# A change to a kernel

A Trainium2 kernel in Tile. Each change is traced through the code before it is run; then its result is given, and at the end why.

## The inputs

From the reference program:

~~~python
kernel_name = 'mk_macaron_d1_jaxref_r8_473f1d'
~~~

The reference program's inputs, by name, type and shape:

~~~text
L0_attn_x: float32 [8, 512, 128]
L0_attn_Wq: float32 [128, 1024]
L0_attn_Wk: float32 [128, 1024]
L0_attn_Wv: float32 [128, 1024]
L0_attn_Wb: float32 [128, 8]
L0_attn_Wa: float32 [128, 8]
L0_attn_Wo: float32 [1024, 128]
L0_attn_ln1_w: float32 [128]
L0_attn_ln1_b: float32 [128]
L0_attn_ln2_w: float32 [128]
L0_attn_ln2_b: float32 [128]
L0_attn_W1: float32 [128, 512]
L0_attn_b1: float32 [512]
L0_attn_W2: float32 [512, 128]
L0_attn_b2: float32 [128]
L0_ffn_w1_w: float32 [512, 128]
L0_ffn_w1_s: float32 [512]
L0_ffn_w2_w: float32 [512, 128]
L0_ffn_w2_s: float32 [512]
L0_ffn_h1_w: float32 [512, 512]
L0_ffn_h1_s: float32 [512]
L0_ffn_h2_w: float32 [512, 512]
L0_ffn_h2_s: float32 [512]
L0_ffn_w3_w: float32 [128, 512]
L0_ffn_w3_s: float32 [128]
~~~

## The kernel

This version passes the check below. Parts that the changes do not touch are left out, as marked.

~~~python
from contextlib import ExitStack
import concourse.bass as bass
import concourse.tile as tile
from concourse import mybir
from concourse.masks import make_identity
from concourse._compat import with_exitstack
F32 = mybir.dt.float32
F16 = mybir.dt.float16
I32 = mybir.dt.int32
AF = mybir.ActivationFunctionType
ALU = mybir.AluOpType
PSUM = bass.MemoryType.PSUM
DRAM = bass.MemoryType.DRAM
P = 128
NB, T, D = 8, 512, 128
V_S1, V_S2, V_H1, V_H2, V_L1W, V_L1B, V_L2W, V_L2B, V_B1 = 0, 4, 8, 12, 16, 17, 18, 19, 20
NVEC = 24
WS = 256.0
HS = 16.0
MD = 4 * (32 * P + 32)
QS = {}
NDB = 3
KN = dict(qsq="act", ksq="act", rs="dve", qg="pool", gp="fp16", fhi="pool", flo="dve", npe=False, ype=False)
BF_FAST = dict(n=2, bp=2, qk=6, a=3, bcB=2, gam=2, kT=1, L=2, kTh=3, kTl=3, v=2, N=1, Zt=2, Za=2, R16=2, Y0=2, r16=1,
               LT=1, Db=2, Dt=2, Dm=2, DT=1, Dtmp=1, Y=2, S=3, zs=1, PT=8, Lh=8, Ll=8, Kt=6, kg=6, qg=6, gc=6, Z=4,
               fx=2, ft=2, fh=8, fl=8, small=2, dr=3)
BF_GEN = dict(BF_FAST)
PSB = dict(F=3, L0=1, L1=1, B=2, T=1)
TCARGS = {"schedule_with_timeline_sim": True}
class Ctx:
    pass
def bc4(ap):
    return ap.unsqueeze(2).to_broadcast([P, 4, P])
def flat(t):
    return t.rearrange("p a b -> p (a b)")
class Kern:
    def __init__(self, nc, tc, ctx, A, C, fast):
        self.nc, self.tc, self.A, self.C, self.fast = nc, tc, A, C, fast
        self.BF = BF_FAST if fast else BF_GEN
        ent = ctx.enter_context
        sfx = "f" if fast else "g"
        self.wp = wp = ent(tc.tile_pool(name="wp" + sfx, bufs=1))
        self.small = ent(tc.tile_pool(name="sm" + sfx, bufs=self.BF["small"]))
        self.pp = ent(tc.tile_pool(name="pp" + sfx, bufs=1, space=PSUM))
        self.dp = ent(tc.tile_pool(name="dp" + sfx, bufs=1, space=DRAM))
        self.x1d = [self.dp.tile([T, D], F32, tag=f"x1d{b}", name=f"x1d{b}") for b in range(NB)]
        self.zd = [self.dp.tile([T, D], F32, tag=f"zd{b}", name=f"zd{b}") for b in range(NB)]
        self.z2d = [self.dp.tile([T, D], F32, tag=f"z2d{b}", name=f"z2d{b}") for b in range(NB)]
        self.pk = ent(tc.tile_pool(name="pk" + sfx, bufs=1))
        self.group, self.before, self.F = None, [], {}
    def act(self, out, src, func, **kw):
        ins = self.nc.scalar.activation(out, src, func, **kw).ins
        if func != self.group:
            self.group, self.before, self.now = func, getattr(self, "now", []), []
        self.now.append(ins)
        for i in self.before:
            self.tc.add_manual_dep(ins, i.name, mybir.DependencyInfo(mybir.DependencyClass.NoSync, mybir.DependencyReason.DATA),
                                   reason="one table at a time")
    def q(self, n):
        return getattr(self.nc, QS.get(n, "sync"))
    def t32(self, tag, name=None, shape=None):
        return self.pk.tile(shape or [P, 4, P], F32, tag=tag, name=name or tag, bufs=self.BF[tag])
    def t16(self, tag, name=None, shape=None):
        return self.pk.tile(shape or [P, 4, P], F16, tag=tag, name=name or tag, bufs=self.BF[tag])
    def ps(self, kind, name, shape=None):
        return self.pp.tile(shape or [P, 4, P], F32, tag="p" + kind, name=name, bufs=PSB[kind])
    def split16(self, src, hi, lo, scale, ehi, elo):
        nc = self.nc
        if ehi is nc.scalar:
            nc.scalar.activation(hi, src, AF.Copy, scale=scale)
        else:
            ehi.tensor_scalar(hi, src, scale, 0.0, ALU.mult, ALU.add)
        if scale == 1.0:
            elo.tensor_tensor(lo, src, hi, ALU.subtract)
        else:
            nc.vector.scalar_tensor_tensor(lo, src, scale, hi, ALU.mult, ALU.subtract)
    def load_ffn(self, names):
        nc, A = self.nc, self.A
        for n in names:
            w = 2048 if n in ("h1", "h2") else 512
            t = self.wp.tile([P, w], F16 if self.fast else F32, tag="F" + n, name="F" + n)
# ... lines 82 to 91 left out
    def load_attn(self):
        nc, A = self.nc, self.A
        def pair(n, w):
            hi = self.wp.tile([P, w], F16, tag=n + "h", name=n + "h")
            lo = self.wp.tile([P, w], F16, tag=n + "l", name=n + "l")
            for i in range(0, w, 512):
                st = self.t32("PT", "stage", [P, 512])
                if n == "W2":
                    nc.sync.dma_start(st.rearrange("p (k o) -> p k o", k=4), A[n].rearrange("(k p) o -> p k o", p=P))
                else:
                    nc.sync.dma_start(st, A[n][:, i : i + 512])
                self.split16(st, hi[:, i : i + 512], lo[:, i : i + 512], WS, nc.scalar, nc.vector)
            return hi, lo
        wst = self.wp.tile([P, 40], F32, tag="wst", name="wst")
        nc.gpsimd.memset(wst, 0.0)
        nc.sync.dma_start(wst[:, 0:8], A["Wb"])
        nc.sync.dma_start(wst[:, 32:40], A["Wa"])
        gh = self.wp.tile([P, 40], F16, tag="Wgh", name="Wgh")
        gl = self.wp.tile([P, 40], F16, tag="Wgl", name="Wgl")
        self.split16(wst, gh, gl, WS, nc.scalar, nc.vector)
        self.Wg = (gh, gl)
        self.Wk, self.Wq, self.Wv = pair("Wk", 1024), pair("Wq", 1024), pair("Wv", 1024)
        self.Wo = self.wp.tile([P, 8, P], F32, tag="Wo", name="Wo")
        nc.sync.dma_start(self.Wo, A["Wo"].rearrange("(h v) d -> v h d", v=P))
        self.A1 = pair("W1", 512)
        self.A2 = tuple(t.rearrange("p (k o) -> p k o", k=4) for t in pair("W2", 512))
        zero = self.wp.tile([P, MD // P], F16, tag="zero", name="zero")
        nc.gpsimd.memset(zero, 0.0)
        self.dd = []
        for i in range(NDB):
            d = [self.dp.tile([16, MD], F16, tag=f"dd{i}{k}", name=f"dd{i}{k}") for k in range(2)]
            for t in d:
                nc.sync.dma_start(t.rearrange("g (s t) -> s g t", s=P), zero.unsqueeze(1).to_broadcast([P, 16, MD // P]))
            self.dd.append(d)
    def load_vec(self):
        nc, A, vec = self.nc, self.A, self.C.vec
        hs = HS if self.fast else 1.0
        self.sc = self.wp.tile([P, 12], F32, tag="sc", name="sc")
        nc.vector.tensor_scalar(self.sc[:, 0:4], vec[:, V_S2 : V_S2 + 4], hs, None, ALU.mult)
        nc.vector.tensor_scalar(self.sc[:, 4:12], vec[:, V_H1 : V_H1 + 8], 1.0 / hs, None, ALU.mult)
        self.w3b = self.wp.tile([P, P], F32, tag="w3b", name="w3b")
        nc.sync.dma_start(self.w3b, A["rows"][0:1, :].to_broadcast([P, P]))
        nc.vector.tensor_scalar(self.w3b, self.w3b, 0.5 / hs, None, ALU.mult)
        self.b2b = self.wp.tile([P, P], F32, tag="b2b", name="b2b")
        nc.sync.dma_start(self.b2b, A["rows"][1:2, :].to_broadcast([P, P]))
    def mm(self, ps, terms):
        seq = []
        for (wh, wl), (xh, xl) in terms:
            seq.append((wh, xh))
            if xl is not None:
                seq.append((wh, xl))
            if wl is not None:
                seq.append((wl, xh))
        for i, (w, x) in enumerate(seq):
            self.nc.tensor.matmul(ps, w, x, start=(i == 0), stop=(i == len(seq) - 1))
    def rsqrt(self, out, var, n, eps, tag, pool_eng):
        nc, small = self.nc, self.small
        h = small.tile([P, n], F32, tag=tag + "h", name="rs_h")
        u = small.tile([P, n], F32, tag=tag + "u", name="rs_u")
        y = small.tile([P, n], F32, tag=tag + "y", name="rs_y")
        nc.vector.tensor_scalar(h, var, 0.5, 0.5 * eps, ALU.mult, ALU.add)
        yield
        magic = float(0x5F3759DF - (1 << 22))
        nc.vector.tensor_scalar(y.bitcast(I32), h.bitcast(I32), -0.5, magic, ALU.mult, ALU.add)
        yield
        for it in range(3):
            o = out if it == 2 else y
            if pool_eng:
                nc.gpsimd.tensor_tensor(u, y, y, ALU.mult)
                nc.gpsimd.tensor_tensor(u, u, h, ALU.mult)
                nc.gpsimd.tensor_scalar(u, u, -1.0, 1.5, ALU.mult, ALU.add)
                nc.gpsimd.tensor_tensor(o, u, y, ALU.mult)
            else:
                nc.vector.tensor_tensor(u, y, y, ALU.mult)
                yield
                nc.vector.scalar_tensor_tensor(u, u, -1.0, h, ALU.mult, ALU.mult)
                yield
                nc.vector.scalar_tensor_tensor(o, u, 1.5, y, ALU.add, ALU.mult)
            yield
    def layernorm(self, src, dst):
        nc, small = self.nc, self.small
        st = small.tile([P, 4, 6], F32, tag="ln_st", name="ln_st")
        mv = small.tile([P, 4, 2], F32, tag="ln_mv", name="ln_mv")
        for c in range(4):
            nc.vector.bn_stats(st[:, c, :], src[:, c, :])
        yield
        for c in range(4):
            nc.vector.bn_aggr(mv[:, c, :], st[:, c, :])
        yield
        rs = small.tile([P, 4], F32, tag="ln_rs", name="ln_rs")
        yield from self.rsqrt(rs, mv[:, :, 1], 4, 1e-5, "ln", False)
        for c in range(4):
            nc.gpsimd.tensor_scalar(dst[:, c, :], src[:, c, :], mv[:, c, 0:1], rs[:, c : c + 1], ALU.subtract, ALU.mult)
        yield
    def tok(self, d):
        return d.rearrange("(c p) d -> p c d", p=P)
    def to_T(self, z, kind):
        p = self.ps(kind, "zT")
        for c in range(4):
            self.nc.tensor.transpose(p[:, c, :], z[:, c, :], self.C.ident)
        return flat(p)
    def split(self, f, dst, n, scale):
        nc = self.nc
        for _ in range(n):
            src = f.act.pop(0)
            if not self.fast:
                dst.append((src,))
                yield
                continue
            hi, lo = self.t16("fh", shape=[P, 512]), self.t16("fl", shape=[P, 512])
            if KN["fhi"] == "act":
                nc.scalar.activation(hi, src, AF.Copy, scale=scale)
            else:
                nc.gpsimd.tensor_scalar(hi, src, scale, 0.0, ALU.mult, ALU.add)
            dst.append((hi, lo))
            yield
            if KN["flo"] == "pool" and scale == 1.0:
                nc.gpsimd.tensor_tensor(lo, src, hi, ALU.subtract)
            elif scale == 1.0:
                nc.vector.tensor_tensor(lo, src, hi, ALU.subtract)
            else:
                nc.vector.scalar_tensor_tensor(lo, src, scale, hi, ALU.mult, ALU.subtract)
            yield
    def f_T(self, f):
        f.ps.append(self.to_T(f.z, "F"))
        yield
    def f_T_act(self, f):
        p = f.ps.pop(0)
        if self.fast:
            zh, zl = self.t16("fh", "fzh", [P, 512]), self.t16("fl", "fzl", [P, 512])
            f.zT = (zh, zl)
            self.nc.scalar.copy(zh, p)
            yield
            self.nc.vector.tensor_tensor(zl, p, zh, ALU.subtract)
        else:
            z32 = self.hid32()
            f.zT = (z32,)
            self.nc.scalar.copy(z32, p)
        yield
    def hid32(self):
        return self.t32("ft" if self.fast else "fh", "hf", [P, 512])
    def f_gate(self, f):
        for j in range(4):
            fs = slice(j * P, (j + 1) * P)
            pa, pb = flat(self.ps("F", "pa")), flat(self.ps("F", "pb"))
            f.ps.append((pa, pb))
            for w, pp in ((self.F["w1"], pa), (self.F["w2"], pb)):
                for i, x in enumerate(f.zT):
                    self.nc.tensor.matmul(pp, w[:, fs], x, start=(i == 0), stop=(i == len(f.zT) - 1))
            yield
    def f_gate_act(self, f):
        nc = self.nc
        for j in range(4):
            pa, pb = f.ps.pop(0)
            si = self.t32("ft", "si", [P, 512])
            self.act(si, pa, AF.Silu, scale=self.C.vec[:, V_S1 + j : V_S1 + j + 1])
            yield
            hf = self.hid32()
            f.act.append(hf)
            nc.vector.scalar_tensor_tensor(hf, pb, self.sc[:, j : j + 1], si, ALU.mult, ALU.mult)
            yield
    def f_h(self, f, l):
        w, hs = self.F[("h1", "h2")[l]], f.lay[l]
        for j in range(4):
            pa = flat(self.ps("F", "pa"))
            f.ps.append(pa)
            for k in range(4):
                for i, x in enumerate(hs[k]):
                    self.nc.tensor.matmul(pa, w[:, k, j * P : (j + 1) * P], x, start=(k == 0 and i == 0),
                                          stop=(k == 3 and i == len(hs[k]) - 1))
                yield
    def f_h_act(self, f, l):
        for j in range(4):
            hf = self.hid32()
            f.act.append(hf)
            o = 4 + 4 * l + j
            self.act(hf, f.ps.pop(0), AF.Gelu, scale=self.sc[:, o : o + 1])
            yield
    def f_o(self, f):
        hs = f.lay[2]
        po = self.ps("F", "po")
        f.ps.append(po)
        for c in range(4):
            for k in range(4):
                for i, x in enumerate(hs[k]):
                    self.nc.tensor.matmul(po[:, c, :], x[:, c * P : (c + 1) * P], self.F["w3"][:, k, :],
                                          start=(k == 0 and i == 0), stop=(k == 3 and i == len(hs[k]) - 1))
            yield
    def f_o_act(self, f):
        nc = self.nc
        tmp = self.t32("ft", "fo")
        nc.vector.tensor_tensor(tmp, f.ps.pop(0), self.w3b.unsqueeze(1).to_broadcast([P, 4, P]), ALU.mult)
        yield
        nc.gpsimd.tensor_tensor(f.x, f.x, tmp, ALU.add)
        self.q("o").dma_start(self.tok(f.dst), f.x)
        yield
    def f_ln(self, f):
        f.z = self.t32("a", "fz")
        yield from self.layernorm(f.x, f.z)
    def f1_ln(self, f):
        f.x = self.t32("fx", "x")
        f.dst = self.x1d[f.b]
        self.nc.sync.dma_start(f.x, self.tok(self.A["x"][f.b]))
        yield
        yield from self.f_ln(f)
    def f2_ln(self, f):
        nc, b = self.nc, f.b
        f.dst = self.A["out"][b]
        z2 = self.t32("a", "z2f")
        nc.sync.dma_start(z2, self.tok(self.z2d[b]))
        x1 = f.x = self.t32("fx", "x1f")
        nc.sync.dma_start(x1, self.tok(self.x1d[b]))
        yield
        f.n = self.t32("a", "n2")
        yield from self.layernorm(z2, f.n)
        nc.gpsimd.tensor_tensor(x1, x1, z2, ALU.add)
        nc.gpsimd.tensor_tensor(x1, x1, self.b2b.unsqueeze(1).to_broadcast([P, 4, P]), ALU.add)
        yield
    def f2_w(self, f):
        f.ps.append(self.to_T(f.n, "F"))
        yield
        for j in range(4):
            pa = flat(self.ps("F", "pa"))
            f.ps.append(pa)
            self.mm(pa, [(sl(self.A1, ALL, slice(j * P, (j + 1) * P)), f.n16)])
            yield
        po = self.ps("F", "po")
        f.ps.append(po)
        for c in range(4):
            self.mm(po[:, c, :], [(sl(f.w[k], ALL, slice(c * P, (c + 1) * P)), sl(self.A2, ALL, k, ALL)) for k in range(4)])
            yield
    def f2_w_act(self, f):
        nc, vec = self.nc, self.C.vec
        nT = self.t32("ft", "nT", [P, 512])
        nc.scalar.activation(nT, f.ps.pop(0), AF.Identity, bias=vec[:, V_L2B : V_L2B + 1], scale=vec[:, V_L2W : V_L2W + 1])
        f.act.append(nT)
        yield
        for j in range(4):
            hf = self.t32("ft", "hf", [P, 512])
            f.act.append(hf)
            self.act(hf, f.ps.pop(0), AF.Gelu, bias=vec[:, V_B1 + j : V_B1 + j + 1], scale=1.0 / WS)
            yield
        nc.vector.scalar_tensor_tensor(f.x, f.ps.pop(0), 1.0 / (WS * HS), f.x, ALU.mult, ALU.add)
        yield
    def f2_w_split(self, f):
        nc = self.nc
        nT = f.act.pop(0)
        nh, nl = self.t16("fh", "n2h", [P, 512]), self.t16("fl", "n2l", [P, 512])
        f.n16 = (nh, nl)
        nc.gpsimd.tensor_scalar(nh, nT, 1.0, 0.0, ALU.mult, ALU.add)
        yield
        nc.vector.tensor_tensor(nl, nT, nh, ALU.subtract)
        yield
        yield from self.split(f, f.w, 4, HS)
    def stage_A1(self, S):
        nc = self.nc
        b = S.b
        x1 = self.t32("a", "x1")
        nc.sync.dma_start(x1, self.tok(self.x1d[b]))
        yield
        z = self.t32("a", "z")
        yield from self.layernorm(x1, z)
        self.q("zd").dma_start(self.tok(self.zd[b]), z)
        yield
        S.n32 = self.t32("a", "n")
        yield from self.layernorm(z, S.n32)
    def stage_A2(self, S):
        nc, C, vec = self.nc, self.C, self.C.vec
        p = self.to_T(S.n32, "B")
        yield
        nT = self.t32("a", "nT", [P, 512])
        nc.scalar.activation(nT, p, AF.Identity, bias=vec[:, V_L1B : V_L1B + 1], scale=vec[:, V_L1W : V_L1W + 1])
        nhl = self.t16("n", "nhl", [P, 2, 512])
        nh, nl = nhl[:, 0], nhl[:, 1]
        S.n = (nh, nl)
        yield
        self.split16(nT, nh, nl, 1.0, nc.gpsimd, nc.gpsimd)
        yield
        pl = self.ps("B", "pl", [40, 512])
        self.mm(pl, [(self.Wg, S.n)])
        yield
        sg = self.t32("a", "sg", [40, 4, P])
        nc.scalar.activation(flat(sg), pl, AF.Tanh, scale=0.5 / WS)
        yield
        nc.vector.tensor_scalar(sg, sg, 0.5, 0.5, ALU.mult, ALU.add)
        yield
        az = self.t32("a", "az", [40, 4, P])
        g = self.t32("a", "g", [40, 4, P])
        R = slice(32, 40)
        nc.vector.memset(g[R], 0.0)
        nc.vector.tensor_copy(az[R], sg[R])
        nc.vector.tensor_copy(g[R, :, 0:1], sg[R, :, 0:1])
        nc.vector.memset(az[R, :, 0:1], 0.0)
        nc.vector.tensor_tensor_scan(flat(g[R]), flat(az[R]), flat(g[R]), 0.0, ALU.mult, ALU.add)
        dt = lambda n, sh, dt: self.dp.tile(sh, dt, tag=n, name=n, bufs=self.BF["dr"])
        S.azd = dt("azd", [4, 8, P], F32)
        S.gd = dt("gd", [4, 8, P], F32)
        self.q("az").dma_start(S.azd.rearrange("c h t -> h c t"), az[R])
        self.q("az").dma_start(S.gd.rearrange("c h t -> h c t"), g[R])
        yield
        pbt = self.ps("B", "pbt", [P, 4, 8])
        for c in range(4):
            nc.tensor.transpose(pbt[:, c, :], sg[0:8, c, :], C.ident[0:8, 0:8])
        yield
        S.bp = self.t32("bp", shape=[P, 4, 8])
        nc.vector.tensor_copy(S.bp, pbt)
        S.ld = [dt("ld", [16, MD], F16) for _ in range(2)]
        yield
    def proj(self, S, c, hg, W):
        ps = flat(self.ps("F", "pproj"))
        ts = slice(c * P, (c + 1) * P)
        hs = slice(hg * 512, (hg + 1) * 512)
        seq = [(S.n[0], W[0]), (S.n[0], W[1]), (S.n[1], W[0])]
        for i, (n, w) in enumerate(seq):
            self.nc.tensor.matmul(ps, n[:, ts], w[:, hs], start=(i == 0), stop=(i == 2))
        return ps
    def stage_B1(self, S, c, hg):
        raw = S.raw[c, hg] = []
        for W in (self.Wk, self.Wq):
            ps = self.proj(S, c, hg, W)
            yield
            s = self.t32("qk")
            raw.append(s)
            self.act(flat(s), ps, AF.Silu, scale=1.0 / WS)
            yield
    def stage_B1n(self, S, c):
        nc, small = self.nc, self.small
        raw = S.raw[c, 0] + S.raw[c, 1]
        ss = small.tile([P, 4, 4], F32, tag="ss", name="ss")
        rn = small.tile([P, 4, 4], F32, tag="rn", name="rn")
        for j in range(4):
            for h in range(4):
                junk = small.tile([P, P], F16, tag="junk", name="junk", bufs=1)
                acc = ss[:, j, h : h + 1]
                s = raw[j][:, h, :]
                if KN["ksq" if j % 2 == 0 else "qsq"] == "act":
                    nc.scalar.activation(junk, s, AF.Square, accum_out=acc)
                else:
                    nc.vector.tensor_tensor_reduce(junk, s, s, 1.0, 0.0, ALU.mult, ALU.add, acc)
                if h % 2 == 1:
                    yield
        yield from self.rsqrt(flat(rn), flat(ss), 16, 1e-6, "l2", KN["rs"] == "pool")
        for j in range(4):
            nc.gpsimd.tensor_tensor(raw[j], raw[j], bc4(rn[:, j, :]), ALU.mult)
            yield
    def heads_T(self, src, kind):
        ps = self.ps(kind, "pkT")
        for h in range(4):
            self.nc.tensor.transpose(ps[:, h, :], src[:, h, :], self.C.ident)
        return ps
# ... lines 442 to 455 left out
    def prod_T(self, ps, x, y):
        for h in range(4):
            self.mm(ps[:, h, :], [(sl(x, ALL, h, ALL), sl(y, ALL, h, ALL))])
            if h % 2 == 1:
                yield
    def stage_B2k(self, S, c, hg, kind="B"):
        nc = self.nc
        G = S.G[c, hg]
# ... lines 464 to 473 left out
        ps = self.heads_T(kn, kind)
# ... lines 475 to 501 left out
    def stage_B2q(self, S, c, hg, kind="B"):
        nc = self.nc
        G = S.G[c, hg]
        kn, qn = S.raw[c, hg]
        ps = self.heads_T(qn, kind)
# ... lines 507 to 522 left out
        if c < 3:
            G.Kt = self.t32("Kt")
            nc.gpsimd.tensor_tensor(G.Kt, kn, G.gam[:, :, 127:128].to_broadcast([P, 4, P]), ALU.mult)
            yield
        G.PT = self.t32("PT")
        nc.vector.tensor_tensor(G.PT, pP, G.gam, ALU.mult)
        yield
        G.Ll = self.t16("Ll")
        nc.gpsimd.tensor_tensor(G.Ll, G.L, G.Lh, ALU.subtract)
        yield
    def stage_I(self, S, p):
        nc = self.nc
        S.dd[p] = dd = self.dd[(2 * S.b + p) % NDB]
        LT = self.t16("LT", shape=[P, 32, 32])
        for h in range(2):
            nc.sync.dma_start(LT[64 * h : 64 * h + 64], diag(S.ld[p], 0, 32, 0, 32))
        yield
        Dm = self.t16("Dm", shape=[P, 32, 16])
        nc.gpsimd.memset(Dm, 0.0)
        for h in range(2):
            nc.gpsimd.memset(flat(Dm)[64 * h : 64 * h + 64, 256 * h : 256 * h + 256 : 17], 1.0)
        yield
        for s in range(31):
            m, j = 31 - s, min(s + 1, 16)
            tv = self.t16("Dtmp", shape=[P, 256])[:, 0 : m * j].rearrange("p (a b) -> p a b", b=j)
            nc.vector.tensor_tensor(
                tv,
                LT[:, s, s + 1 : 32].unsqueeze(2).to_broadcast([P, m, j]),
                Dm[:, s : s + 1, 0:j].to_broadcast([P, m, j]),
                ALU.mult,
            )
            yield
            nc.vector.tensor_tensor(Dm[:, s + 1 : 32, 0:j], Dm[:, s + 1 : 32, 0:j], tv, ALU.subtract)
            yield
        DT = self.t16("DT", shape=[P, 16, 32])
        nc.vector.tensor_copy(DT, Dm.rearrange("p s t -> p t s"))
        for h in range(2):
            ps = slice(64 * h, 64 * h + 64)
            self.q("dd").dma_start(diag(dd[0], 0, 32, 16 * h, 16 * h + 16), Dm[ps])
            self.q("dd").dma_start(diag(dd[1], 16 * h, 16 * h + 16, 0, 32), DT[ps])
        yield
    def stage_T(self, S, c, hg):
        nc, C = self.nc, self.C
        G = S.G[c, hg]
        Db, Dt = self.t16("Db"), self.t16("Dt")
        g0 = c % 2 * 8 + hg * 4
        for k, t in enumerate((Db, Dt)):
            nc.sync.dma_start(t, full(S.dd[c // 2][k][g0 : g0 + 4]))
        yield
        pm = self.ps("T", "pm")
        for h in range(4):
            nc.tensor.matmul(pm[:, h, :], G.Lh[:, h, :], Db[:, h, :], start=True, stop=not KN["npe"])
            if KN["npe"]:
                nc.tensor.matmul(pm[:, h, :], C.id16, C.nid16, start=False, stop=True)
        yield
        N = self.t16("N")
# ... lines 579 to 584 left out
        for it in range(3):
            pz = self.ps("T", "pz")
            for h in range(4):
                nc.tensor.matmul(pz[:, h, :], N[:, h, :], U[:, h, :], start=True, stop=True)
            yield
            if it > 0:
                an = self.t16("Za")
                nc.vector.tensor_tensor(an, acc, U, ALU.subtract if it == 1 else ALU.add)
                acc = an
                yield
            if it < 2:
                U = self.t16("Zt")
                nc.scalar.copy(U, pz)
            else:
                G.Z = self.t16("Z")
                nc.vector.tensor_tensor(G.Z, acc, pz, ALU.subtract)
            yield
    def stage_V(self, S, c):
        nc = self.nc
        for hg in range(2):
            ps = self.proj(S, c, hg, self.Wv)
            yield
            v = self.t32("v")
            S.G[c, hg].v = v
            self.act(flat(v), ps, AF.Silu, scale=1.0 / WS)
            yield
    def stage_L(self, S, c, hg):
        nc, C = self.nc, self.C
        G = S.G[c, hg]
        h0 = hg * 4
        S0 = S.St.get(hg)
        if c > 0:
            pr = self.ps(f"L{hg}", "pr")
            for h in range(4):
                nc.tensor.matmul(pr[:, h, :], G.kg[:, h, :], S0[:, h, :], start=True, stop=True)
            yield
        v = G.v
        if c > 0:
            nc.vector.tensor_tensor(v, v, pr, ALU.subtract)
            yield
        R16 = self.t16("R16")
        nc.scalar.copy(R16, v)
        yield
        py = self.ps(f"L{hg}", "py")
# ... lines 629 to 644 left out
            nc.tensor.matmul(pc[:, h, :], G.Z[:, h, :], r16[:, h, :], start=True, stop=not KN["ype"])
# ... lines 646 to 668 left out
    def stage_O(self, S, c, hg):
        nc = self.nc
        G = S.G[c, hg]
        h0 = hg * 4
        po = self.ps(f"L{hg}", "poT")
# ... lines 674 to 691 left out
        if hg == 1:
            self.q("z2").dma_start(self.z2d[S.b][cs, :], S.z2[c])
        yield
def full(d):
    return d[:, 0 : P * P].rearrange("g (s t) -> s g t", t=P)
def diag(d, r0, r1, c0, c1):
    blk = d.rearrange("g (i x) -> g i x", i=4)[:, :, 0 : 32 * P].rearrange("g i (s t) -> g i s t", t=P)
    return blk[:, :, r0:r1, c0:c1]
def sl(pair, *idx):
    return tuple(None if p is None else p[idx] for p in pair)
ALL = slice(None)
def run_all(*gens):
    for g in gens:
        for _ in g:
            pass
def chain(*gens):
    for g in gens:
        yield from g
def program(k):
    St = []
    for b in range(NB):
        S = Ctx()
        S.b = b
        S.f1, S.f2 = Ctx(), Ctx()
        for f in (S.f1, S.f2):
            f.b, f.ps, f.act, f.w, f.lay = b, [], [], [], ([], [], [])
        S.G = {(c, hg): Ctx() for c in range(4) for hg in range(2)}
        S.raw, S.St, S.z2, S.dd = {}, {}, {}, {}
        St.append(S)
    def both(stage, S, c):
        for hg in range(2):
            run_all(stage(S, c, hg))
    def gate(f):
        run_all(k.f_T(f), k.f_T_act(f))
        pipe(k.f_gate(f), 1, k.f_gate_act(f), 2, k.split(f, f.lay[0], 4, 1.0))
    def hid(f, l):
        pipe(k.f_h(f, l), 4, k.f_h_act(f, l), 1, k.split(f, f.lay[l + 1], 4, HS))
    def last(f):
        run_all(k.f_o(f), k.f_o_act(f))
    def f2w(f):
        pe, ac, sp = k.f2_w(f), k.f2_w_act(f), k.f2_w_split(f)
        for g, n in ((pe, 1), (ac, 1), (sp, 2)):
            take(g, n)
        for _ in range(4):
            for g, n in ((pe, 1), (ac, 1), (sp, 2)):
                take(g, n)
        run_all(pe, ac, sp)
    def at(b):
        return St[b] if 0 <= b < NB else None
    def step(b, c):
        S, S1, S2, S3, R = at(b), at(b + 1), at(b + 2), at(b + 3), at(b - 1)
        if S:
            run_all(k.stage_V(S, c))
        if S1:
            both(k.stage_B1, S1, c)
        f = {0: S2 and S2.f1, 2: R and R.f2}.get(c)
        if f:
            gate(f)
        if S1:
            run_all(k.stage_B1n(S1, c))
        Sq, cq = (S1, c - 1) if c else (S, 3)
        if Sq:
            for hg in range(2):
                run_all(k.stage_B2k(Sq, cq, hg), k.stage_B2q(Sq, cq, hg))
            if cq % 2:
                run_all(k.stage_I(Sq, cq // 2))
        if S:
            run_all(k.stage_L(S, c, 0), k.stage_L(S, c, 1), k.stage_O(S, c, 0), k.stage_O(S, c, 1))
        St_, ct = (S, c + 1) if c < 3 else (S1, 0)
        if St_:
            both(k.stage_T, St_, ct)
        if c == 0:
            if R:
                run_all(k.f2_ln(R.f2))
            if S2:
                hid(S2.f1, 0)
        if c == 1:
            if S2:
                hid(S2.f1, 1)
                last(S2.f1)
            if R:
                f2w(R.f2)
                run_all(k.f_ln(R.f2))
        if c == 2:
            if R:
                hid(R.f2, 0)
            if S2:
                run_all(k.stage_A1(S2), k.stage_A2(S2))
        if c == 3:
            if R:
                hid(R.f2, 1)
                last(R.f2)
            if S3:
                run_all(k.f1_ln(S3.f1))
    f = St[0].f1
    g = k.f1_ln(f)
    take(g, 1)
    k.load_ffn(("w1", "w2"))
    run_all(g)
    k.load_vec()
    gate(f)
    k.load_ffn(("h1", "h2", "w3"))
    hid(f, 0)
    hid(f, 1)
    last(f)
    k.load_attn()
    run_all(k.stage_A1(St[0]), k.stage_A2(St[0]))
    if NB > 1:
        run_all(k.f1_ln(St[1].f1))
    for b in range(-1, NB + 1):
        for c in range(4):
            step(b, c)
def take(g, n):
    for _ in range(n):
        next(g, None)
def pipe(a, n, b, m, c):
    for _ in range(4):
        take(a, n)
        take(b, m)
        take(c, 2)
    run_all(a, b, c)
@with_exitstack
def macaron_kernel(ctx: ExitStack, tc: tile.TileContext, A):
    nc = tc.nc
    C = Ctx()
    const = ctx.enter_context(tc.tile_pool(name="const", bufs=1))
    C.ident = const.tile([P, P], F32, tag="ident", name="ident")
    make_identity(nc, C.ident)
    if KN["npe"] or KN["ype"]:
        C.id16 = const.tile([P, P], F16, tag="id16", name="id16")
        nc.vector.tensor_copy(C.id16, C.ident)
    if KN["npe"]:
        C.nid16 = const.tile([P, P], F16, tag="nid16", name="nid16")
        nc.vector.tensor_scalar(C.nid16, C.ident, -1.0, None, ALU.mult)
    C.vec = const.tile([P, NVEC], F32, tag="vec", name="vec")
# ... lines 827 to 842 left out
def kernel(**inputs):
# ... lines 844 to 847 left out
    arrays, A = {}, {}
    for k, v in layout(inputs).items():
        arrays["in_" + k] = v
        A[k] = nc.dram_tensor("in_" + k, v.shape, mybir.dt.from_np(v.dtype), kind="ExternalInput").ap()
    A["out"] = nc.dram_tensor("out_0", (NB, T, D), F32, kind="ExternalOutput").ap()
# ... lines 853 to 857 left out
~~~

## The check

Each version is built for the chip and then run in the instruction-level simulator with its race detector on. The run must end, and the outputs must be finite and agree with the reference within bounds. A version can fail by a data race, a semaphore race, a deadlock, NaN or inf, wrong values, a read of memory that it has not written, or a refusal by the build. The simulator fills memory that was never written with NaN and refuses most reads of bytes that still belong to an earlier tile. Tile gives a tile its slot at its first write; tiles of one tag take their slots in the order in which the code first writes them, while other ready work may be reordered; a deadlock over slots is found when the kernel is built.

## Change 1, to the kernel above

~~~diff
--- before.py
+++ after.py
@@ -27,6 +27,13 @@
 BF_GEN = dict(BF_FAST)
 PSB = dict(F=3, L0=1, L1=1, B=2, T=1)
 TCARGS = {"schedule_with_timeline_sim": True}
+TAIL = (2, 2)
+LAG = True
+PH = dict(f1_ln=(4, 3), f1_g=(3, 0), f1_h=(3, 0), f1_o=(3, 1), A1=(2, 2), A2=(2, 2),
+          f2_ln=(-1, 0), f2_w=(-1, 1), f2_g=(-1, 2), f2_h=(-1, 2), f2_o=(-1, 3))
+SILU = ("f1_g", "f2_g")
+GELU = ("f2_ln", "f1_h", "f1_o", "f2_w", "f2_h", "A1", "A2", "f2_o", "f1_ln")
+PRO = (("f1_ln", 1), ("A1", 0), ("f1_g", 1), ("A2", 0), ("f1_h", 1), ("f1_o", 1), ("f1_ln", 2))
 class Ctx:
     pass
 def bc4(ap):
@@ -146,9 +153,7 @@
             self.nc.tensor.matmul(ps, w, x, start=(i == 0), stop=(i == len(seq) - 1))
     def rsqrt(self, out, var, n, eps, tag, pool_eng):
         nc, small = self.nc, self.small
-        h = small.tile([P, n], F32, tag=tag + "h", name="rs_h")
-        u = small.tile([P, n], F32, tag=tag + "u", name="rs_u")
-        y = small.tile([P, n], F32, tag=tag + "y", name="rs_y")
+        h, u, y = (small.tile([P, 4 if tag == "ln" else n], F32, tag=tag + x, name="rs_" + x)[:, 0:n] for x in "huy")
         nc.vector.tensor_scalar(h, var, 0.5, 0.5 * eps, ALU.mult, ALU.add)
         yield
         magic = float(0x5F3759DF - (1 << 22))
@@ -168,28 +173,38 @@
                 yield
                 nc.vector.scalar_tensor_tensor(o, u, 1.5, y, ALU.add, ALU.mult)
             yield
-    def layernorm(self, src, dst):
+    def layernorm(self, src, dst, eng=None):
         nc, small = self.nc, self.small
+        n = src.shape[1]
         st = small.tile([P, 4, 6], F32, tag="ln_st", name="ln_st")
         mv = small.tile([P, 4, 2], F32, tag="ln_mv", name="ln_mv")
-        for c in range(4):
+        for c in range(n):
             nc.vector.bn_stats(st[:, c, :], src[:, c, :])
         yield
-        for c in range(4):
+        for c in range(n):
             nc.vector.bn_aggr(mv[:, c, :], st[:, c, :])
         yield
         rs = small.tile([P, 4], F32, tag="ln_rs", name="ln_rs")
-        yield from self.rsqrt(rs, mv[:, :, 1], 4, 1e-5, "ln", False)
-        for c in range(4):
-            nc.gpsimd.tensor_scalar(dst[:, c, :], src[:, c, :], mv[:, c, 0:1], rs[:, c : c + 1], ALU.subtract, ALU.mult)
-        yield
-    def tok(self, d):
-        return d.rearrange("(c p) d -> p c d", p=P)
+        yield from self.rsqrt(rs[:, 0:n], mv[:, 0:n, 1], n, 1e-5, "ln", False)
+        for c in range(n):
+            (eng or nc.gpsimd).tensor_scalar(dst[:, c, :], src[:, c, :], mv[:, c, 0:1], rs[:, c : c + 1], ALU.subtract, ALU.mult)
+        yield
+    def tok(self, d, c0=0, n=4):
+        return d[c0 * P : (c0 + n) * P, :].rearrange("(c p) d -> p c d", p=P)
     def to_T(self, z, kind):
         p = self.ps(kind, "zT")
-        for c in range(4):
+        n = z.shape[1]
+        for c in range(n):
             self.nc.tensor.transpose(p[:, c, :], z[:, c, :], self.C.ident)
-        return flat(p)
+        return flat(p)[:, 0 : n * P]
+    def f16(self, f, n):
+        return (self.t16("fh", n + "h", [P, 512])[:, 0 : f.n * P], self.t16("fl", n + "l", [P, 512])[:, 0 : f.n * P])
+    def f32(self, f, n, tag="ft"):
+        return self.t32(tag, n, [P, 512])[:, 0 : f.n * P]
+    def fps(self, f, n):
+        return flat(self.ps("F", n))[:, 0 : f.n * P]
+    def tiles(self, f, tag, n):
+        return self.t32(tag, n)[:, 0 : f.n, :]
     def split(self, f, dst, n, scale):
         nc = self.nc
         for _ in range(n):
@@ -198,7 +213,7 @@
                 dst.append((src,))
                 yield
                 continue
-            hi, lo = self.t16("fh", shape=[P, 512]), self.t16("fl", shape=[P, 512])
+            hi, lo = self.f16(f, "f")
             if KN["fhi"] == "act":
                 nc.scalar.activation(hi, src, AF.Copy, scale=scale)
             else:
@@ -218,22 +233,22 @@
     def f_T_act(self, f):
         p = f.ps.pop(0)
         if self.fast:
-            zh, zl = self.t16("fh", "fzh", [P, 512]), self.t16("fl", "fzl", [P, 512])
+            zh, zl = self.f16(f, "fz")
             f.zT = (zh, zl)
             self.nc.scalar.copy(zh, p)
             yield
             self.nc.vector.tensor_tensor(zl, p, zh, ALU.subtract)
         else:
-            z32 = self.hid32()
+            z32 = self.hid32(f)
             f.zT = (z32,)
             self.nc.scalar.copy(z32, p)
         yield
-    def hid32(self):
-        return self.t32("ft" if self.fast else "fh", "hf", [P, 512])
+    def hid32(self, f):
+        return self.f32(f, "hf", "ft" if self.fast else "fh")
     def f_gate(self, f):
         for j in range(4):
             fs = slice(j * P, (j + 1) * P)
-            pa, pb = flat(self.ps("F", "pa")), flat(self.ps("F", "pb"))
+            pa, pb = self.fps(f, "pa"), self.fps(f, "pb")
             f.ps.append((pa, pb))
             for w, pp in ((self.F["w1"], pa), (self.F["w2"], pb)):
                 for i, x in enumerate(f.zT):
@@ -243,17 +258,17 @@
         nc = self.nc
         for j in range(4):
             pa, pb = f.ps.pop(0)
-            si = self.t32("ft", "si", [P, 512])
+            si = self.f32(f, "si")
             self.act(si, pa, AF.Silu, scale=self.C.vec[:, V_S1 + j : V_S1 + j + 1])
             yield
-            hf = self.hid32()
+            hf = self.hid32(f)
             f.act.append(hf)
             nc.vector.scalar_tensor_tensor(hf, pb, self.sc[:, j : j + 1], si, ALU.mult, ALU.mult)
             yield
     def f_h(self, f, l):
         w, hs = self.F[("h1", "h2")[l]], f.lay[l]
         for j in range(4):
-            pa = flat(self.ps("F", "pa"))
+            pa = self.fps(f, "pa")
             f.ps.append(pa)
             for k in range(4):
                 for i, x in enumerate(hs[k]):
@@ -262,16 +277,16 @@
                 yield
     def f_h_act(self, f, l):
         for j in range(4):
-            hf = self.hid32()
+            hf = self.hid32(f)
             f.act.append(hf)
             o = 4 + 4 * l + j
             self.act(hf, f.ps.pop(0), AF.Gelu, scale=self.sc[:, o : o + 1])
             yield
     def f_o(self, f):
         hs = f.lay[2]
-        po = self.ps("F", "po")
+        po = self.ps("F", "po")[:, 0 : f.n, :]
         f.ps.append(po)
-        for c in range(4):
+        for c in range(f.n):
             for k in range(4):
                 for i, x in enumerate(hs[k]):
                     self.nc.tensor.matmul(po[:, c, :], x[:, c * P : (c + 1) * P], self.F["w3"][:, k, :],
@@ -279,55 +294,55 @@
             yield
     def f_o_act(self, f):
         nc = self.nc
-        tmp = self.t32("ft", "fo")
-        nc.vector.tensor_tensor(tmp, f.ps.pop(0), self.w3b.unsqueeze(1).to_broadcast([P, 4, P]), ALU.mult)
-        yield
-        nc.gpsimd.tensor_tensor(f.x, f.x, tmp, ALU.add)
-        self.q("o").dma_start(self.tok(f.dst), f.x)
+        tmp = self.tiles(f, "ft", "fo")
+        nc.vector.tensor_tensor(tmp, f.ps.pop(0), self.w3b.unsqueeze(1).to_broadcast([P, f.n, P]), ALU.mult)
+        yield
+        f.eng.tensor_tensor(f.x, f.x, tmp, ALU.add)
+        self.q("o").dma_start(self.tok(f.dst, f.c0, f.n), f.x)
         yield
     def f_ln(self, f):
-        f.z = self.t32("a", "fz")
-        yield from self.layernorm(f.x, f.z)
+        f.z = self.tiles(f, "a", "fz")
+        yield from self.layernorm(f.x, f.z, f.eng)
     def f1_ln(self, f):
-        f.x = self.t32("fx", "x")
+        f.x = self.tiles(f, "fx", "x")
         f.dst = self.x1d[f.b]
-        self.nc.sync.dma_start(f.x, self.tok(self.A["x"][f.b]))
+        self.nc.sync.dma_start(f.x, self.tok(self.A["x"][f.b], f.c0, f.n))
         yield
         yield from self.f_ln(f)
     def f2_ln(self, f):
         nc, b = self.nc, f.b
         f.dst = self.A["out"][b]
-        z2 = self.t32("a", "z2f")
-        nc.sync.dma_start(z2, self.tok(self.z2d[b]))
-        x1 = f.x = self.t32("fx", "x1f")
-        nc.sync.dma_start(x1, self.tok(self.x1d[b]))
-        yield
-        f.n = self.t32("a", "n2")
-        yield from self.layernorm(z2, f.n)
-        nc.gpsimd.tensor_tensor(x1, x1, z2, ALU.add)
-        nc.gpsimd.tensor_tensor(x1, x1, self.b2b.unsqueeze(1).to_broadcast([P, 4, P]), ALU.add)
+        z2 = self.tiles(f, "a", "z2f")
+        nc.sync.dma_start(z2, self.tok(self.z2d[b], f.c0, f.n))
+        x1 = f.x = self.tiles(f, "fx", "x1f")
+        nc.sync.dma_start(x1, self.tok(self.x1d[b], f.c0, f.n))
+        yield
+        f.nrm = self.tiles(f, "a", "n2")
+        yield from self.layernorm(z2, f.nrm, f.eng)
+        f.eng.tensor_tensor(x1, x1, z2, ALU.add)
+        f.eng.tensor_tensor(x1, x1, self.b2b.unsqueeze(1).to_broadcast([P, f.n, P]), ALU.add)
         yield
     def f2_w(self, f):
-        f.ps.append(self.to_T(f.n, "F"))
+        f.ps.append(self.to_T(f.nrm, "F"))
         yield
         for j in range(4):
-            pa = flat(self.ps("F", "pa"))
+            pa = self.fps(f, "pa")
             f.ps.append(pa)
             self.mm(pa, [(sl(self.A1, ALL, slice(j * P, (j + 1) * P)), f.n16)])
             yield
-        po = self.ps("F", "po")
+        po = self.ps("F", "po")[:, 0 : f.n, :]
         f.ps.append(po)
-        for c in range(4):
+        for c in range(f.n):
             self.mm(po[:, c, :], [(sl(f.w[k], ALL, slice(c * P, (c + 1) * P)), sl(self.A2, ALL, k, ALL)) for k in range(4)])
             yield
     def f2_w_act(self, f):
         nc, vec = self.nc, self.C.vec
-        nT = self.t32("ft", "nT", [P, 512])
+        nT = self.f32(f, "nT")
         nc.scalar.activation(nT, f.ps.pop(0), AF.Identity, bias=vec[:, V_L2B : V_L2B + 1], scale=vec[:, V_L2W : V_L2W + 1])
         f.act.append(nT)
         yield
         for j in range(4):
-            hf = self.t32("ft", "hf", [P, 512])
+            hf = self.f32(f, "hf")
             f.act.append(hf)
             self.act(hf, f.ps.pop(0), AF.Gelu, bias=vec[:, V_B1 + j : V_B1 + j + 1], scale=1.0 / WS)
             yield
@@ -336,7 +351,7 @@
     def f2_w_split(self, f):
         nc = self.nc
         nT = f.act.pop(0)
-        nh, nl = self.t16("fh", "n2h", [P, 512]), self.t16("fl", "n2l", [P, 512])
+        nh, nl = self.f16(f, "n2")
         f.n16 = (nh, nl)
         nc.gpsimd.tensor_scalar(nh, nT, 1.0, 0.0, ALU.mult, ALU.add)
         yield
@@ -708,13 +723,16 @@
     for g in gens:
         yield from g
 def program(k):
+    def ffn(b, c0=0, n=4, eng=None):
+        f = Ctx()
+        f.b, f.c0, f.n, f.eng = b, c0, n, eng or k.nc.gpsimd
+        f.ps, f.act, f.w, f.lay = [], [], [], ([], [], [])
+        return f
     St = []
     for b in range(NB):
         S = Ctx()
         S.b = b
-        S.f1, S.f2 = Ctx(), Ctx()
-        for f in (S.f1, S.f2):
-            f.b, f.ps, f.act, f.w, f.lay = b, [], [], [], ([], [], [])
+        S.f1, S.f2 = ffn(b), ffn(b)
         S.G = {(c, hg): Ctx() for c in range(4) for hg in range(2)}
         S.raw, S.St, S.z2, S.dd = {}, {}, {}, {}
         St.append(S)
@@ -738,15 +756,41 @@
         run_all(pe, ac, sp)
     def at(b):
         return St[b] if 0 <= b < NB else None
+    def f2w_ln(f):
+        f2w(f)
+        run_all(k.f_ln(f))
+    def last_(f):
+        hid(f, 1)
+        last(f)
+    work = {
+        "f1_ln": lambda S: run_all(k.f1_ln(S.f1)), "f1_g": lambda S: gate(S.f1), "f1_h": lambda S: hid(S.f1, 0),
+        "f1_o": lambda S: last_(S.f1),
+        "f2_ln": lambda S: run_all(k.f2_ln(S.f2)), "f2_w": lambda S: f2w_ln(S.f2), "f2_g": lambda S: gate(S.f2),
+        "f2_h": lambda S: hid(S.f2, 0), "f2_o": lambda S: last_(S.f2),
+        "A1": lambda S: run_all(k.stage_A1(S)), "A2": lambda S: run_all(k.stage_A2(S)),
+    }
+    done = set()
+    def do(name, n):
+        if 0 <= n < NB and (name, n) not in done:
+            done.add((name, n))
+            work[name](St[n])
+    def late(names, b, c):
+        for name in names:
+            if PH[name][1] == c:
+                n = b + PH[name][0]
+                if name[:2] == "f2" and LAG:
+                    if n - 1 < NB - 2:
+                        do(name, n - 1)
+                    if n < NB - 2:
+                        continue
+                do(name, n)
     def step(b, c):
-        S, S1, S2, S3, R = at(b), at(b + 1), at(b + 2), at(b + 3), at(b - 1)
+        S, S1 = at(b), at(b + 1)
         if S:
             run_all(k.stage_V(S, c))
         if S1:
             both(k.stage_B1, S1, c)
-        f = {0: S2 and S2.f1, 2: R and R.f2}.get(c)
-        if f:
-            gate(f)
+        late(SILU, b, c)
         if S1:
             run_all(k.stage_B1n(S1, c))
         Sq, cq = (S1, c - 1) if c else (S, 3)
@@ -760,29 +804,7 @@
         St_, ct = (S, c + 1) if c < 3 else (S1, 0)
         if St_:
             both(k.stage_T, St_, ct)
-        if c == 0:
-            if R:
-                run_all(k.f2_ln(R.f2))
-            if S2:
-                hid(S2.f1, 0)
-        if c == 1:
-            if S2:
-                hid(S2.f1, 1)
-                last(S2.f1)
-            if R:
-                f2w(R.f2)
-                run_all(k.f_ln(R.f2))
-        if c == 2:
-            if R:
-                hid(R.f2, 0)
-            if S2:
-                run_all(k.stage_A1(S2), k.stage_A2(S2))
-        if c == 3:
-            if R:
-                hid(R.f2, 1)
-                last(R.f2)
-            if S3:
-                run_all(k.f1_ln(S3.f1))
+        late(GELU, b, c)
     f = St[0].f1
     g = k.f1_ln(f)
     take(g, 1)
@@ -795,12 +817,26 @@
     hid(f, 1)
     last(f)
     k.load_attn()
-    run_all(k.stage_A1(St[0]), k.stage_A2(St[0]))
-    if NB > 1:
-        run_all(k.f1_ln(St[1].f1))
-    for b in range(-1, NB + 1):
+    done.update((n, 0) for n in ("f1_ln", "f1_g", "f1_h", "f1_o"))
+    for name, n in PRO:
+        do(name, n)
+    n = NB - 1
+    done.update((name, n) for name in work if name[:2] == "f2")
+    parts = {}
+    c0 = 0
+    for m in TAIL:
+        parts[c0 + m - 1] = ffn(n, c0, m, k.nc.vector)
+        c0 += m
+    for b in range(-1, NB):
         for c in range(4):
             step(b, c)
+            if b == n and c in parts:
+                f = parts[c]
+                run_all(k.f2_ln(f))
+                f2w_ln(f)
+                gate(f)
+                hid(f, 0)
+                last_(f)
 def take(g, n):
     for _ in range(n):
         next(g, None)
~~~

### Trace

1. Hunks in order.
 - Constants: TAIL, LAG, PH, SILU, GELU and PRO are added. `BF_FAST` keeps `a=3, fx=2` and PSB keeps `F=3`.
 - `rsqrt`: h, u, y are allocated by a comprehension, as [P,4] for tag "ln", and sliced to n.
 - `layernorm`: the chunk count comes from `src.shape[1]`, with an optional engine for the last op.
 - `tok`, `to_T`: a chunk range, and slices of the PSUM tile.
 - New helpers f16, f32, fps, tiles: full-size tiles under the old tags fh/fl, ft, pF, fx/a, sliced to f.n.
 - The f_* stages use those helpers. `f.eng` replaces gpsimd, and `f.n` as a tile becomes `f.nrm`.
 - `program`: the `ffn` constructor, the `work` table, `do`, `late` and the `done` set. The hard-coded schedule is removed. Block 7's second FFN becomes two parts of two chunks, run inside `step(7, 1)` and `step(7, 3)`. The loop ends at b=7.

2. Shapes. For f.n=2, `tiles` gives [P,2,P], `tok(d,2,2)` gives rows 256..511 as [P,2,128], and `fps` gives [P,256]. `f_o` and `f2_w` loop c over 2 chunks into `po[:, 0:2, :]`. `mv[:, 0:n, 1]` is [P,2] and matches h. All agree.

3. Names. Does anything still read `f.n` as a tile? `f2_w` reads `f.nrm`, which `f2_ln` writes. `ffn` sets b, c0, n and eng before any use. Both lists `f.ps` and `f.act` start empty. Closed by the line `f.ps, f.act, f.w, f.lay = [], [], [], ([], [], [])`.

4. Engine legality for `f.eng = k.nc.vector`. The operations are SBUF tensor_tensor and tensor_scalar with [P,1] scalars, full partitions, all in one start quadrant. These are legal on VectorE.

5. Prologue. PRO runs f1_ln(1), A1(0), f1_g(1), A2(0), f1_h(1), f1_o(1), f1_ln(2). Tag "a" through A1(0): fz1, x1, z fill three slots. The tile n then needs one, and x1 is released once z is written. Transposes for gate(1) then free fz1. In A2(0), nT follows n32's transposes, and sg, az, g reuse slots already drained. No cycle here.
 - x1d0 is written by `last(f)` before A1(0) reads it.

6. First trips, b=-1. c=0: f1_g(2), f1_h(2). c=1: f1_o(2). c=2: A1(1), A2(1), whose x1d1 came from PRO. c=3: f1_ln(3). For f2, n=-2, and `do` rejects negatives. Block 0's first attention work finds `S.n` from A2(0), and B1 at b=-1 uses S1=0. The order is sound.

7. Middle trip, b=3. f2 names: n=2. `n - 1 < NB - 2` is 1<6, so do(1); then 2<6 continues. So block 1's second FFN runs two blocks behind.
 - fx (2 slots): the f1 tile lives from c=3 to the next c=1, and the f2 tile from c=0 to c=3. GELU lists f2_o before f1_ln, so at c=3 the f2 tile's store precedes the new f1 tile. At most two are live.
 - "a" (3 slots): n2 is held c=0 to c=1, fz from c=1 to gate at c=2, and A1 comes after that gate. It fits.
 - z2d1 was written by stage_O during b=1, before it is read.

8. Last trip, b=7. f2 names: n=6. `5 < 6` gives do(name, 5). `6 < 6` is false, so do(name, 6) runs too. Blocks 5 and 6 are therefore both processed in the same four phases:
 - c=0: f2_ln(5), f2_ln(6).
 - c=1: f2_w(5) with f_ln, f2_w(6) with f_ln.
 - c=2: gates and hid 0 of 5 and 6.
 - c=3: hid 1 and last of 5 and 6.
 Coverage is complete: 0..4 at b=2..6, 5 and 6 here, 7 by parts.

9. Tag fx at b=7. `x1 = f.x = self.tiles(f, "fx", "x1f")` takes one slot for block 5 and the other for block 6 at c=0. f1_ln(7) ran at b=3 and its tile is long gone. Each x1f is last read by `dma_start(self.tok(f.dst, f.c0, f.n), f.x)` in f_o_act, called at c=3. `parts` has keys 1 and 3 (c0+m-1: 0+2-1, 2+2-1). So after `step(7, 1)`, part 0 calls f2_ln, whose x1f is a third fx tile, with both slots held by blocks 5 and 6.

10. Question: can blocks 5 and 6 finish ahead of part 0, as ready work reordered? Their remaining path starts at gate(5), called in `step(7, 2)`. Its `to_T(f.z, "F")` first-writes a pF tile. Tiles of tag pF are first written in code order, and part 0's pF tiles come earlier: f2_w's zT, pa, po, then gate's zT.
 - Part 0's gate zT is a transpose of its fz, which is layernorm of f.x, which needs x1f loaded into an fx slot.
 - So x1f(part 0) waits for the store of block 5 or 6. That waits for gate(5)'s pF tile, which waits behind part 0's gate zT, which waits for x1f(part 0). The loop is closed.

11. Tag "a" gives a second loop. At the same point fz5 and fz6 are live, since their readers are the gates at c=2. Part 0's z2f takes the third slot. n2 is written by `tensor_scalar(dst..., src...)` reading z2f, so z2f cannot be released first. n2 has no slot until gate(5) transposes fz5, and that pF tile is ordered behind part 0's `to_T(f.nrm, "F")`, which reads n2. This is a cycle on its own.

12. Could the count at c=0 be less tight than assumed? For "a", z2f5, n2(5), z2f6 fill three slots and n2(6) reuses z2f5's, which is released after `x1 += z2`. Both f2_w then complete, so the pairs fz5/fz6 and x1f5/x1f6 really are resident at part 0. Pool sizes are read from `self.BF[tag]`, which the diff leaves at a=3, fx=2.

13. The remaining place, part 1 after `step(7, 3)`, comes after last(5) and last(6), so its tiles would find slots. Parts of stage_L, stage_O, load_ffn and macaron_kernel are left out. The cycle uses only printed stages.

14. Weighing. The steady schedule and shapes hold. The final trip asks for three fx tiles where two exist, and for four live "a" tiles where three exist, and the releases lie behind pF tiles ordered later. Both cycles are independent of timing, so the forecast is a slot deadlock, found while the kernel is being built and before any value is computed.

Verdict before the run: it deadlocks (chance of passing: 4 in 100).

### Result

The version deadlocked.

~~~text
DeadlockException: Deadlock detected!
Tile x1f_19750 (needed by I-19751, InstDMACopy from kernel.py::318) is waiting for a slot of tag 'fx' of pool 'pkf' (bufs=2); all of that tag's slots are held by x1f_19215, x1f_19251.
Tile S_20302 (needed by I-20303, InstTensorTensor from kernel.py::680) is waiting for a slot of tag 'S' (without tag= or offset=, a tile's tag is its name) of pool 'pkf' (bufs=3); all of that tag's slots are held by S_19335, S_19376, S_20261.
Tile z2_20625 (needed by I-20626, InstDMACopy from kernel.py::705) is waiting for a slot of tag 'zs' of pool 'pkf' (bufs=1); all of that tag's slots are held by z2_20320.
Tile n2_19752 (needed by I-19774, InstTensorScalarPtr from kernel.py::190) is waiting for a slot of tag 'a' of pool 'pkf' (bufs=3); all of that tag's slots are held by fz_19587, fz_19718, z2f_19748.
If the tiles on a line above must be live at the same time, raise bufs= for their tag or give some of them another tag.
  line 889, in kernel: with _tile.TileContext(nc) as tc:
~~~

## Trying a fix

Steps 9 and 11 hold: x1f_19750 is part 0's third fx tile, against x1f_19215 and x1f_19251; n2_19752 is the fourth "a" tile, behind fz_19587, fz_19718 and z2f_19748. Blocks 5 and 6 must not both surround part 0, so block 5 has to catch up at b=6.

~~~diff
--- before.py
+++ after.py
@@ -780,7 +780,7 @@
                 n = b + PH[name][0]
                 if name[:2] == "f2" and LAG:
-                    if n - 1 < NB - 2:
+                    if n - 1 < NB - 3:
                         do(name, n - 1)
-                    if n < NB - 2:
+                    if n < NB - 3:
                         continue
                 do(name, n)
~~~

Blocks 4 and 5 now share b=6, where no f1 or A stage runs, and block 6 is alone at b=7. Part 0 then needs two fx tiles and three "a" tiles, which fit. Coverage stays complete. The pair at b=6 fills all eight fh slots between gate and hid; three pF and two ft slots let the fourth matmul group finish and free them. A fault in later code hidden by this deadlock is the main remaining risk. Chance of passing: 77 in 100.

The patched version passed the check.

The run confirms that the build finds slots for every tile and that the outputs agree; the patched version was not run on a chip. The patch cures the fault. It gives up one block of lag for block 5 and its pairing with block 6 at the last trip. The words "must not" and "has to catch up" in the text of the try are too strong: larger `fx` and `a` counts could also break both cycles, though whether they fit in SBUF is not shown.

## Why change 1 failed

Two rules from the statement of the check decide the case: a tile takes its slot at its first write, and tiles of one tag are first written in code order. A release that lies behind a later `pF` tile therefore cannot come to the aid of work whose own `pF` tile must be written earlier and itself waits for that release. Before the change, each trip ran the second FFN of at most one block, `R`, and block 7 had trip 8 to itself, so no other second FFN held `fx` or `a` tiles beside it. The `S` and `zs` lines are likely consequences, since `stage_V` at c=2 also takes `pF`; parts of `stage_L` and `stage_O` are left out.

On a chip. The build stops while the instructions are being ordered, so no program exists and nothing reaches a chip.

The trace in hindsight. The forecast was right. Step 8 decided it by finding that blocks 5 and 6 both run at `b=7`; steps 9 to 11 turned that into two slot cycles. One detail is false: step 1 says the two parts of block 7 run inside `step(7, 1)` and `step(7, 3)`, but the loop runs each after that call of `step` returns, as step 9 has it; the forecast does not rest on it. The result settles step 12's doubt: both pairs are resident when part 0 starts. The trace did not mention the `S` and `zs` waits, which are likely downstream. Step 13's claim that part 1 would find slots could not be tested in the failing version, whose build stopped. In the patched version part 1 did find them, after block 6 and part 0, the only other second-FFN work of that trip.

To carry over. When a change delays work by one block and adds a catch-up at the last trip, count the live tiles per tag at that trip. Then check whether the code that would release them needs a tile of a shared tag that is first written later than the waiting work's own.
